# A change to a kernel

A Trainium2 kernel in Tile for eight cores. Each change is traced through the code before it is run; then its result is given, and at the end why.

## The inputs

From the reference program:

~~~python
kernel_name = 'mk_flamingo_gated_d1_seqx_r8_5dbd93'
~~~

The reference program's inputs, by name, type and shape, before any split over the cores:

~~~text
x: bfloat16 [8, 128, 256]
ctx_2048: bfloat16 [8, 128, 256]
g_xattn: bfloat16 [1]
g_ffn: bfloat16 [1]
L0_xattn_ssm_kernel: bfloat16 [16, 256]
L0_xattn_D: bfloat16 [16]
L0_ffn_w_norm: bfloat16 [256]
L0_ffn_w_router: bfloat16 [256, 32]
L0_ffn_w_gate: bfloat16 [32, 256, 176]
L0_ffn_w_up: bfloat16 [32, 256, 176]
L0_ffn_w_down: bfloat16 [32, 176, 256]
L0_ffn_sw_gate: bfloat16 [256, 704]
L0_ffn_sw_up: bfloat16 [256, 704]
L0_ffn_sw_down: bfloat16 [704, 256]
L0_ffn_w_shared_gate: bfloat16 [256, 1]
~~~

## The kernel

This version passes the check below.

~~~python
import numpy as np
import ml_dtypes
import concourse.bass as bass
from concourse import mybir
from concourse.libnrt import (
    PhysicalAddress,
    get_dma_mask_from_physical,
    logical_to_physical_core_id,
)
ACT = mybir.ActivationFunctionType
ALU = mybir.AluOpType
BF = mybir.dt.bfloat16
F32 = mybir.dt.float32
ALL8 = ("core_a", "core_b", "hbm")
NCORE = 8
P = 128
FR = mybir.dt.float32r
POOL = mybir.EngineType.Pool
SP = mybir.EngineType.SP
ACTE = mybir.EngineType.Activation
GROUP4 = ("core_b", "hbm")
def input_shard_spec():
    return {
        "x": (None, ALL8, None),
        "ctx_2048": (None, ALL8, None),
        "L0_xattn_ssm_kernel": (ALL8, None),
        "L0_xattn_D": (ALL8,),
        "L0_ffn_w_gate": (GROUP4, None, None),
        "L0_ffn_w_up": (GROUP4, None, None),
        "L0_ffn_w_down": (GROUP4, None, None),
    }
def _order_tables():
    b = np.arange(P) // 16
    r = np.arange(P) % 16
    before_b = b[:, None] < b[None, :]
    same_b = b[:, None] == b[None, :]
    before_r = r[:, None] < r[None, :]
    t = np.stack([before_b | (same_b & before_r), before_b | same_b, before_b], axis=1)
    return t.astype(np.float32).astype(ml_dtypes.bfloat16)
def kernel(tc, ins, outs):
    nc = tc.nc
    order_t = nc.inline_tensor(_order_tables(), name="order_tab")
    with (
        tc.sbuf_pool(name="sb", bufs=1) as sb,
        tc.psum_pool(name="ps", bufs=1) as ps,
        tc.tile_pool(name="dr", bufs=1, space=bass.MemoryType.DRAM) as dr,
    ):
        _body(tc, nc, ins, outs[0], sb, ps, order_t, dr)
def _arms(tc, engines):
    for arm in tc.SwitchCoreId(engines, n=128):
        chip = arm.logical - arm.logical % NCORE
        yield arm, arm.logical % NCORE, chip
def _to(arm, chip, rank):
    dst = logical_to_physical_core_id(chip + rank, arm.node_id_4)
    pa = PhysicalAddress.from_phys(dst)
    return pa, get_dma_mask_from_physical(arm.pa.phys, dst)
def _body(tc, nc, ins, out, sb, ps, order_t, dr):
    def S(shape, dt, name):
        return sb.tile(shape, dt, name=name)
    def bank(shape, dt=F32):
        return ps.tile(shape, dt, tag="bank", bufs=6, name="bank")
    def acc(shape, dt=F32):
        return ps.tile(shape, dt, tag="acc", bufs=2, name="acc")
    xin = S([P, 3, 2, P], BF, "xin")
    gm_all = S([P, NCORE, 64], BF, "gm_all")
    part_in = S([P, 3, 256], BF, "part_in")
    fin_dr = dr.tile([8, P, 256], BF, name="fin_dr")
    with tc.collective(
        replica_groups=[list(range(NCORE))],
        shared_outs=[xin[:], gm_all[:], part_in[:], fin_dr[:]],
        sems=4,
    ) as cc, tc.manual_schedule():
        _compute(tc, nc, ins, out, S, bank, acc, order_t, cc, xin, gm_all, part_in, fin_dr)
def _compute(tc, nc, ins, out, S, bank, acc, order_t, cc, xin, gm_all, part_in, fin_dr):
    s_x, s_g, s_p, s_f = cc.sems
    ksb = S([1, 2, P], BF, "ksb")
    d_sb = S([1, 2], BF, "d_sb")
    kpad = S([1, 2, 256], F32, "kpad")
    ctx_sb = S([P, 256], BF, "ctx_sb")
    x_sb = S([P, 256], BF, "x_sb")
    ta_bf = S([P, 2, P], BF, "ta_bf")
    ta = S([P, 2, P], FR, "ta")
    tb = S([P, 2, P], F32, "tb")
    ident = S([P, P], BF, "ident")
    identr = S([P, P], FR, "identr")
    ident32 = S([P, P], F32, "ident32")
    flip = S([P, P], BF, "flip")
    mhalf = S([P, 1], F32, "mhalf")
    warm = S([P, 512], BF, "warm")
    gts = S([P, 2], BF, "gts")
    tg = S([P, 2], F32, "tg")
    wn = S([P, 2], BF, "wn")
    wn32 = S([P, 2], F32, "wn32")
    wr = S([P, 2, 32], BF, "wr")
    wsg = S([P, 2, 1], BF, "wsg")
    rw = S([P, 2, 34], FR, "rw")
    order_sb = S([P, 3, P], BF, "order_sb")
    swg = S([P, 2, 704], BF, "swg")
    swu = S([P, 2, 704], BF, "swu")
    swd = S([P, 6, 256], BF, "swd")
    wg = S([P, 2, 8 * 176], BF, "wg")
    wu = S([P, 2, 8 * 176], BF, "wu")
    wd = S([P, 11, 256], BF, "wd")
    xT = S([P, 2, P], BF, "xT")
    xTr = S([P, 2, P], FR, "xTr")
    gm = S([P, 64], BF, "gm")
    part_out = S([P, 3, 256], BF, "part_out")
    fin = S([P, 256], BF, "fin")
    ksrc = ins["L0_xattn_ssm_kernel"]
    nc.sync.dma_start(out=ksb[:], in_=ksrc[:, 0:P].rearrange("(o h) l -> o h l", o=1))
    nc.scalar.dma_start(out=d_sb[:], in_=ins["L0_xattn_D"][:].rearrange("(o h) -> o h", o=1))
    nc.sync.dma_start(out=ctx_sb[:], in_=ins["ctx_2048"][:, :, :].rearrange("b r l -> (b r) l"))
    nc.scalar.dma_start(out=x_sb[:], in_=ins["x"][:, :, :].rearrange("b r l -> (b r) l"))
    k_ap = ksrc[:, :]
    nc.sync.dma_start(
        out=ta_bf[:], in_=bass.AP(k_ap.tensor, k_ap.offset + 1, [[1, P], [256, 2], [1, P]])
    )
    dum = S([1, 2], F32, "dum")
    nc.vector.memset(dum[:], 0.0)
    nc.scalar.activation(dum[:, 0:1], dum[:, 1:2], ACT.Tanh)
    nc.vector.memset(warm[:], 0.0)
    nc.vector.memset(kpad[:, :, 0:P], 0.0)
    nc.gpsimd.memset(ident32[:], 0.0)
    nc.gpsimd.affine_select(
        out=ident32[:], in_=ident32[:], compare_op=ALU.not_equal, fill=1.0, base=0,
        pattern=[[-1, P]], channel_multiplier=1,
    )
    nc.gpsimd.tensor_copy(ident[:], ident32[:])
    nc.gpsimd.memset(flip[:], 0.0)
    nc.gpsimd.affine_select(
        out=flip[:], in_=flip[:], compare_op=ALU.not_equal, fill=1.0, base=1 - P,
        pattern=[[1, P]], channel_multiplier=1,
    )
    nc.gpsimd.tensor_copy(identr[:], ident32[:])
    nc.gpsimd.memset(mhalf[:], -0.5)
    def warm_up(n):
        wp = acc([P, 512])
        for _ in range(n):
            nc.tensor.matmul(wp[:], lhsT=warm[:, 0:P], rhs=warm[:], start=True, stop=True)
    def rsqrt(v, mul, eps, nm):
        t = S([P, 1], F32, nm + "t")
        r = S([P, 1], F32, nm + "r")
        nc.gpsimd.tensor_scalar(t[:], v, mul, eps, ALU.mult, ALU.add)
        nc.gpsimd.tensor_tensor(r[:], t[:], mhalf[:], ALU.pow)
        return r
    nc.vector.tensor_copy(kpad[:, :, P:256], ksb[:])
    nc.vector.tensor_add(kpad[:, :, P], ksb[:, :, 0], d_sb[:])
    p_ap = kpad[:]
    for h, eng in enumerate((nc.scalar, nc.sync)):
        eng.dma_start(
            out=tb[:, h],
            in_=bass.AP(p_ap.tensor, p_ap.offset + P + 256 * h, [list(p_ap.ap[0]), [-1, P], [1, P]]),
        )
    for i, n in enumerate(("g_xattn", "g_ffn")):
        nc.sync.dma_start(out=gts[:, i : i + 1], in_=ins[n][:].partition_broadcast(P))
    nc.sync.dma_start(out=wn[:], in_=ins["L0_ffn_w_norm"][:].rearrange("(p k) -> p k", k=2))
    nc.sync.dma_start(out=wr[:], in_=ins["L0_ffn_w_router"][:, :].rearrange("(p k) e -> p k e", k=2))
    nc.sync.dma_start(out=wsg[:], in_=ins["L0_ffn_w_shared_gate"][:, :].rearrange("(p k) e -> p k e", k=2))
    for w, n in ((wg, "L0_ffn_w_gate"), (wu, "L0_ffn_w_up")):
        dst = w[:].rearrange("p k (e f) -> p k e f", f=176)
        s = ins[n][:, :, :].rearrange("e (p k) f -> p k e f", k=2)
        for k in range(2):
            nc.sync.dma_start(out=dst[:, k], in_=s[:, k])
    nc.sync.dma_start(out=order_sb[:], in_=order_t[:, :, :])
    warm_up(5)
    kT = S([P, 2, P], BF, "kT")
    ktp = bank([P, 2, P], BF)
    for mc in range(2):
        nc.tensor.transpose(ktp[:, mc], ctx_sb[:, mc * P : (mc + 1) * P], ident[:])
    nc.scalar.copy(kT[:], ktp[:])
    mvq = S([P, 2], F32, "mvq")
    stq = S([P, 6], F32, "stq")
    nc.vector.bn_stats(stq[:], x_sb[:])
    nc.vector.bn_aggr(mvq[:], stq[:])
    rq = rsqrt(mvq[:, 1:2], 1.0, 1e-5, "q")
    q_sb = S([P, 256], FR, "q_sb")
    tap = bank([P, 2, P])
    nc.tensor.matmul(tap[:], lhsT=flip[:], rhs=ta_bf[:], start=True, stop=True)
    nc.scalar.copy(ta[:], tap[:])
    kv = S([P, 2, 2, 512], FR, "kv")
    def products(eng, mc, h):
        kk = kT[:, mc].rearrange("p (b h i) -> p h b i", b=8, h=2)[:, h]
        eng.tensor_tensor(
            kv[:, mc, h].rearrange("p (b i j) -> p b i j", b=8, i=8),
            kk.unsqueeze(3).broadcast_to([P, 8, 8, 8]),
            kk.unsqueeze(2).broadcast_to([P, 8, 8, 8]),
            ALU.mult,
        )
    products(nc.vector, 0, 0)
    products(nc.gpsimd, 1, 0)
    products(nc.vector, 0, 1)
    nc.vector.tensor_scalar(q_sb[:], x_sb[:], mvq[:, 0:1], rq[:], ALU.subtract, ALU.mult)
    products(nc.vector, 1, 1)
    warm_up(4)
    qtp = bank([P, 2, P])
    for lc in range(2):
        nc.tensor.matmul(qtp[:, lc], lhsT=q_sb[:, lc * P : (lc + 1) * P], rhs=identr[:], start=True, stop=True)
    qT = S([P, 2, P], F32, "qT")
    nc.scalar.copy(qT[:], qtp[:])
    nc.scalar.activation(tg[:], gts[:], ACT.Tanh)
    nc.gpsimd.tensor_copy(wn32[:], wn[:])
    nc.gpsimd.tensor_copy(rw[:, :, 0:32], wr[:])
    nc.gpsimd.tensor_copy(rw[:, :, 32:33], wsg[:])
    nc.gpsimd.tensor_copy(rw[:, :, 33:34], wsg[:])
    warm_up(1)
    tbr = tb[:].bitcast(FR)
    z = S([P, 2, 8, P], FR, "z")
    yps = {}
    for lc, h in ((0, 0), (0, 1), (1, 0), (1, 1)):
        yp = yps[lc, h] = bank([P, 512])
        if lc == 0:
            nc.tensor.matmul(yp[:], lhsT=tbr[:, h], rhs=kv[:, 0, h], start=True, stop=True)
        else:
            nc.tensor.matmul(yp[:], lhsT=ta[:, h], rhs=kv[:, 0, h], start=True, stop=False)
            nc.tensor.matmul(yp[:], lhsT=tbr[:, h], rhs=kv[:, 1, h], start=False, stop=True)
    def times_q(lc, h, i0, i1):
        nc.vector.tensor_mul(
            z[:, lc].rearrange("p i (b h j) -> p h b i j", b=8, h=2)[:, h, :, i0:i1],
            yps[lc, h][:].rearrange("p (b i j) -> p b i j", b=8, i=8)[:, :, i0:i1],
            qT[:, lc].rearrange("p (b h i) -> p h b i", b=8, h=2)[:, h, :, i0:i1]
            .unsqueeze(3).broadcast_to([P, 8, i1 - i0, 8]),
        )
    x1 = S([P, 2, P], F32, "x1")
    st1 = S([P, 2, 6], F32, "st1")
    mv1 = S([P, 2], F32, "mv1")
    def residual(lc, xa):
        nc.vector.scalar_tensor_tensor(
            x1[:, lc], xa[:], tg[:, 0:1], x_sb[:, lc * P : (lc + 1) * P], ALU.mult, ALU.add
        )
        nc.vector.bn_stats(st1[:, lc], x1[:, lc])
    def sum_i(xa, lc, i0, i1):
        for i in range(i0, i1):
            nc.tensor.matmul(xa[:], lhsT=z[:, lc, i], rhs=identr[:], start=(i == 0), stop=(i == 7))
    xa0 = acc([P, P])
    xa1 = acc([P, P])
    times_q(0, 0, 0, 8)
    times_q(0, 1, 0, 8)
    sum_i(xa0, 0, 0, 8)
    times_q(1, 0, 0, 8)
    times_q(1, 1, 0, 4)
    sum_i(xa1, 1, 0, 4)
    times_q(1, 1, 4, 8)
    residual(0, xa0)
    sum_i(xa1, 1, 4, 8)
    residual(1, xa1)
    nc.vector.bn_aggr(mv1[:], st1[:])
    rs = rsqrt(mv1[:, 1:2], 1.0 + 1e-6, 1e-11, "s")
    x1f = x1[:].rearrange("p a l -> p (a l)")
    xc = S([P, 256], FR, "xc")
    diag = S([P, P], FR, "diag")
    nc.vector.tensor_scalar(xc[:], x1f, mv1[:, 0:1], None, ALU.subtract)
    nc.vector.tensor_scalar(diag[:], ident32[:], rs[:], None, ALU.mult)
    warm_up(2)
    for k in range(2):
        xnp = bank([P, P])
        nc.tensor.matmul(xnp[:], lhsT=xc[:, k::2], rhs=diag[:], start=True, stop=True)
        if k == 0:
            nc.scalar.activation(xT[:, k], xnp[:], ACT.Copy, scale=wn32[:, k : k + 1])
            xnp0 = xnp
        else:
            nc.vector.tensor_scalar(xT[:, k], xnp[:], wn32[:, k : k + 1], None, ALU.mult)
            nc.vector.tensor_scalar(xTr[:, 0], xnp0[:], wn32[:, 0:1], None, ALU.mult)
            nc.scalar.activation(xTr[:, k], xnp[:], ACT.Copy, scale=wn32[:, k : k + 1])
    for arm, me, chip in _arms(tc, [POOL]):
        for d in (1, 2, 3):
            pa, mask = _to(arm, chip, me ^ d)
            cc.remote_dma(
                xin[:, d - 1], xT[:], remote_sem=s_x, pid=pa.pnc, routing_id=pa.rid, dma_engine_mask=mask
            )
    cc.wait_inc(s_x, 48, acquire=[xin[:]])
    h_own = S([P, 11, P], BF, "h_own")
    hs_own = S([P, 11, P], BF, "hs_own")
    hs = S([P, 11, 384], BF, "hs")
    h1 = S([P, 11, 384], BF, "h1")
    hw_own = S([P, 11, P], BF, "hw_own")
    hw = S([P, 11, 384], BF, "hw")
    wbc = S([P, 4, P], BF, "wbc")
    owns = []
    def own_mm(s0, s1):
        gp = bank([P, s1 - s0, P])
        up = bank([P, s1 - s0, P])
        for w, dst in ((wg, gp), (wu, up)):
            for s in range(s0, s1):
                for k in range(2):
                    nc.tensor.matmul(
                        dst[:, s - s0], lhsT=w[:, k, s::11], rhs=xT[:, k], start=(k == 0), stop=(k == 1)
                    )
        owns.append((s0, s1, gp, up))
    def own_act(n):
        s0, s1, gp, up = owns[n]
        nc.scalar.activation(hs_own[:, s0:s1], gp[:], ACT.Silu)
        nc.vector.tensor_mul(h_own[:, s0:s1], up[:], hs_own[:, s0:s1])
    own_mm(0, 4)
    lg = acc([P, 34])
    for k in range(2):
        nc.tensor.matmul(lg[:], lhsT=xTr[:, k], rhs=rw[:, k], start=(k == 0), stop=(k == 1))
    own_mm(4, 8)
    own_mm(8, 11)
    lgs = S([P, 33], F32, "lgs")
    nc.vector.tensor_copy(lgs[:], lg[:, 0:33])
    top = S([P, 8], F32, "top")
    nc.vector.max(top[:], lgs[:, 0:32])
    nmax = S([P, 1], F32, "nmax")
    nc.vector.tensor_scalar(nmax[:], top[:, 0:1], -1.0, None, ALU.mult)
    msk = S([P, 32], F32, "msk")
    nc.vector.tensor_scalar(msk[:], lgs[:, 0:32], top[:, 3:4], None, ALU.is_ge)
    ex = S([P, 32], F32, "ex")
    zs = S([P, 1], F32, "zs")
    nc.scalar.activation(ex[:], lgs[:, 0:32], ACT.Exp, bias=nmax[:], accum_out=zs[:])
    eg = S([P, 1], F32, "eg")
    nc.scalar.activation(eg[:], lgs[:, 32:33], ACT.Exp, scale=-1.0)
    nc.vector.tensor_copy(gm[:, 32:64], msk[:])
    rz = S([P, 1], F32, "rz")
    nc.vector.reciprocal(rz[:], zs[:])
    nc.vector.scalar_tensor_tensor(gm[:, 0:32], ex[:], rz[:], msk[:], ALU.mult, ALU.mult)
    i_g = cc.remote_dma_broadcast_einops(gm_all[:], gm[:], remote_sem=s_g, repeat="R p f -> S p R f")
    cc.wait_inc(s_g, i_g, acquire=[gm_all[:]])
    for n in range(3):
        own_act(n)
    sg_tg = S([P, 1], F32, "sg_tg")
    nc.vector.tensor_scalar(eg[:], eg[:], 1.0, None, ALU.add)
    nc.vector.reciprocal(sg_tg[:], eg[:])
    r1 = rsqrt(mv1[:, 1:2], 1.0, 1e-5, "r1")
    r1t = S([P, 1], F32, "r1t")
    nc.gpsimd.tensor_mul(r1t[:], r1[:], tg[:, 1:2])
    nc.gpsimd.tensor_mul(sg_tg[:], sg_tg[:], tg[:, 1:2])
    base = S([P, 256], F32, "base")
    nc.gpsimd.tensor_scalar(base[:], x1f, mv1[:, 0:1], r1t[:], ALU.subtract, ALU.mult)
    nc.gpsimd.tensor_add(base[:], base[:], x1f)
    def gate_up(s):
        gp = bank([P, 3, P])
        up = bank([P, 3, P])
        for w, dst in ((wg, gp), (wu, up)):
            for k in range(2):
                nc.tensor.matmul(dst[:], lhsT=w[:, k, s::11], rhs=xin[:, :, k], start=(k == 0), stop=(k == 1))
        nc.scalar.activation(hs[:, s], gp[:].rearrange("p a t -> p (a t)"), ACT.Silu)
        nc.vector.tensor_mul(h1[:, s], up[:].rearrange("p a t -> p (a t)"), hs[:, s])
    def weigh(s, eng):
        eng.tensor_mul(hw[:, s], h1[:, s], wbc[:, 1:4].rearrange("p a t -> p (a t)"))
    for s in range(3):
        gate_up(s)
    pid = nc.vector.partition_id()
    e0 = 8 * (pid % 4)
    b0 = pid % 2
    b1 = (pid // 2) % 2
    half = (pid // 4) * 4
    slots = [pid, (pid // 2) * 2 + (1 - b0), half + (2 - 2 * b1) + b0, half + (2 - 2 * b1) + (1 - b0)]
    mine = S([P, 8, 8], BF, "mine")
    nc.vector.tensor_copy(mine[:], gm_all[:, :, 32:64][:, :, bass.ds(e0, 8)])
    pos = acc([P, 8, 8])
    mms = [(0, slice(0, 8), None)]
    mms += [(1, slice(c + 1, 8), c) for c in range(7)]
    mms += [(2, slice(0, c), c) for c in range(1, 8)]
    for n, (t, cols, c) in enumerate(mms):
        rhs = mine[:] if c is None else mine[:, c : c + 1].broadcast_to([P, cols.stop - cols.start, 8])
        nc.tensor.matmul(pos[:, cols], lhsT=order_sb[:, t], rhs=rhs, start=(n == 0), stop=(n == len(mms) - 1))
    gate_up(3)
    w_exp = S([P, 4, 8, 16], BF, "w_exp")
    gmf = gm_all[:].rearrange("p c e -> p (c e)")
    posf = pos[:].rearrange("p c e -> p (c e)")
    for d, c in enumerate(slots):
        nc.vector.scalar_tensor_tensor(
            w_exp[:, d],
            posf[:, bass.ds(c * 8, 8)].unsqueeze(2).broadcast_to([P, 8, 16]),
            128.0,
            gmf[:, bass.ds(c * 64 + e0, 8)].unsqueeze(2).broadcast_to([P, 8, 16]),
            ALU.is_lt,
            ALU.mult,
        )
    gate_up(4)
    wbp = acc([P, 4, P])
    for d in range(4):
        nc.tensor.matmul(
            wbp[:, d], lhsT=w_exp[:, d].rearrange("p e f -> p (e f)"), rhs=ident[:], start=True, stop=True
        )
    nc.scalar.copy(wbc[:], wbp[:])
    nc.gpsimd.memset(swd[0:64, 5, :], 0.0)
    nc.gpsimd.tensor_copy(swg[0:1, 0, 0:1], mine[0:1, 0, 0:1])
    nc.sync.dma_start(out=swg[:], in_=ins["L0_ffn_sw_gate"][:, :].rearrange("(p k) f -> p k f", k=2))
    nc.sync.dma_start(out=swu[:], in_=ins["L0_ffn_sw_up"][:, :].rearrange("(p k) f -> p k f", k=2))
    nc.sync.dma_start(
        out=wd[:],
        in_=ins["L0_ffn_w_down"][:, :, :].rearrange("e f c -> (e f) c").rearrange("(n s) c -> n s c", s=11),
    )
    sd = ins["L0_ffn_sw_down"]
    nc.sync.dma_start(out=swd[:, 0:5, :], in_=sd[0:640, :].rearrange("(s p) c -> p s c", p=P))
    nc.sync.dma_start(out=swd[64:128, 5, :], in_=sd[640:704, :])
    for s in range(5, 11):
        gate_up(s)
        weigh(s - 5, nc.gpsimd)
        if s >= 7:
            weigh(s - 1, nc.vector)
    weigh(10, nc.vector)
    sh = S([P, 6, P], BF, "sh")
    shg = S([P, 6, P], BF, "shg")
    def shared(c0, c1):
        gp = bank([P, c1 - c0, P])
        up = bank([P, c1 - c0, P])
        for w, dst in ((swg, gp), (swu, up)):
            for c in range(c0, c1):
                f0 = min(128 * c, 576)
                for k in range(2):
                    nc.tensor.matmul(
                        dst[:, c - c0], lhsT=w[:, k, f0 : f0 + P], rhs=xT[:, k], start=(k == 0), stop=(k == 1)
                    )
        nc.scalar.activation(shg[:, c0:c1], gp[:], ACT.Silu)
        nc.vector.tensor_mul(sh[:, c0:c1], up[:], shg[:, c0:c1])
    shared(0, 4)
    for d in (1, 2, 3):
        ap = acc([P, 256])
        for s in range(11):
            nc.tensor.matmul(
                ap[:], lhsT=hw[:, s, (d - 1) * P : d * P], rhs=wd[:, s], start=(s == 0), stop=(s == 10)
            )
        nc.scalar.copy(part_out[:, d - 1], ap[:])
        for arm, me, chip in _arms(tc, [POOL]):
            pa, mask = _to(arm, chip, me ^ d)
            cc.remote_dma(
                part_in[:, d - 1], part_out[:, d - 1], remote_sem=s_p,
                pid=pa.pnc, routing_id=pa.rid, dma_engine_mask=mask,
            )
    cc.wait_inc(s_p, 48, acquire=[part_in[:]])
    nc.vector.tensor_mul(hw_own[:], h_own[:], wbc[:, 0:1].broadcast_to([P, 11, P]))
    shared(4, 6)
    shp = acc([P, 256])
    for c in range(6):
        nc.tensor.matmul(shp[:], lhsT=sh[:, c], rhs=swd[:, c], start=(c == 0), stop=(c == 5))
    nc.vector.scalar_tensor_tensor(base[:], shp[:], sg_tg[:], base[:], ALU.mult, ALU.add)
    acco = acc([P, 256])
    for s in range(11):
        nc.tensor.matmul(acco[:], lhsT=hw_own[:, s], rhs=wd[:, s], start=(s == 0), stop=False)
    for d in range(3):
        nc.tensor.matmul(acco[:], lhsT=ident[:], rhs=part_in[:, d], start=False, stop=(d == 2))
    nc.vector.scalar_tensor_tensor(fin[:], acco[:], tg[:, 1:2], base[:], ALU.mult, ALU.add)
    for arm, me, chip in _arms(tc, [POOL, SP]):
        pa, mask = _to(arm, chip, 0)
        cc.remote_dma(
            fin_dr[:, 16 * me : 16 * me + 16, :], fin[:], remote_sem=s_f,
            pid=pa.pnc, routing_id=pa.rid, dma_engine_mask=mask,
        )
        if me == 0:
            n = sum(
                get_dma_mask_from_physical(
                    logical_to_physical_core_id(chip + r, arm.node_id_4), arm.pa.phys
                ).bit_count()
                for r in range(NCORE)
            )
            cc.wait_inc(s_f, n, acquire=[fin_dr[:]])
            nc.sync.dma_start(out=out[:, :, :], in_=fin_dr[:])
~~~

## The check

Each version is built for the chip and then run in the instruction-level simulator with its race detector on. The run must end, and the outputs must be finite and agree with the reference within bounds. A version can fail by a data race, a semaphore race, a deadlock, NaN or inf, wrong values, a read of memory that it has not written, or a refusal by the build. The simulator fills memory that was never written with NaN and refuses most reads of bytes that still belong to an earlier tile. Tile gives a tile its slot at its first write; tiles of one tag take their slots in the order in which the code first writes them, while other ready work may be reordered; a deadlock over slots is found when the kernel is built.

## Change 1, to the kernel above

~~~diff
--- before.py
+++ after.py
@@ -86,6 +86,7 @@
     ident32 = S([P, P], F32, "ident32")
     flip = S([P, P], BF, "flip")
     mhalf = S([P, 1], F32, "mhalf")
+    euler = S([P, 33], F32, "euler")
     warm = S([P, 512], BF, "warm")
     gts = S([P, 2], BF, "gts")
     tg = S([P, 2], F32, "tg")
@@ -111,13 +112,25 @@
     nc.scalar.dma_start(out=d_sb[:], in_=ins["L0_xattn_D"][:].rearrange("(o h) -> o h", o=1))
     nc.sync.dma_start(out=ctx_sb[:], in_=ins["ctx_2048"][:, :, :].rearrange("b r l -> (b r) l"))
     nc.scalar.dma_start(out=x_sb[:], in_=ins["x"][:, :, :].rearrange("b r l -> (b r) l"))
+    wsrc = [
+        (w[:].rearrange("p k (e f) -> p k e f", f=176)[:, k], ins[n][:, :, :].rearrange("e (p k) f -> p k e f", k=2)[:, k])
+        for w, n in ((wg, "L0_ffn_w_gate"), (wu, "L0_ffn_w_up"))
+        for k in range(2)
+    ]
+    nc.sync.dma_start(out=wsrc[0][0][:, 0:4], in_=wsrc[0][1][:, 0:4])
     k_ap = ksrc[:, :]
     nc.sync.dma_start(
         out=ta_bf[:], in_=bass.AP(k_ap.tensor, k_ap.offset + 1, [[1, P], [256, 2], [1, P]])
     )
+    pid = nc.vector.partition_id()
+    e0 = 8 * (pid % 4)
+    b0 = pid % 2
+    b1 = (pid // 2) % 2
+    half = (pid // 4) * 4
+    slots = [pid, (pid // 2) * 2 + (1 - b0), half + (2 - 2 * b1) + b0, half + (2 - 2 * b1) + (1 - b0)]
     dum = S([1, 2], F32, "dum")
     nc.vector.memset(dum[:], 0.0)
-    nc.scalar.activation(dum[:, 0:1], dum[:, 1:2], ACT.Tanh)
+    nc.scalar.activation(dum[:, 0:1], dum[:, 1:2], ACT.Silu)
     nc.vector.memset(warm[:], 0.0)
     nc.vector.memset(kpad[:, :, 0:P], 0.0)
     nc.gpsimd.memset(ident32[:], 0.0)
@@ -133,36 +146,34 @@
     )
     nc.gpsimd.tensor_copy(identr[:], ident32[:])
     nc.gpsimd.memset(mhalf[:], -0.5)
+    nc.gpsimd.memset(euler[:], float(np.e))
     def warm_up(n):
         wp = acc([P, 512])
         for _ in range(n):
             nc.tensor.matmul(wp[:], lhsT=warm[:, 0:P], rhs=warm[:], start=True, stop=True)
-    def rsqrt(v, mul, eps, nm):
-        t = S([P, 1], F32, nm + "t")
+    def rsqrt(v, eps, nm):
         r = S([P, 1], F32, nm + "r")
-        nc.gpsimd.tensor_scalar(t[:], v, mul, eps, ALU.mult, ALU.add)
-        nc.gpsimd.tensor_tensor(r[:], t[:], mhalf[:], ALU.pow)
+        nc.gpsimd.tensor_scalar(r[:], v, eps, -0.5, ALU.add, ALU.pow)
         return r
     nc.vector.tensor_copy(kpad[:, :, P:256], ksb[:])
     nc.vector.tensor_add(kpad[:, :, P], ksb[:, :, 0], d_sb[:])
     p_ap = kpad[:]
-    for h, eng in enumerate((nc.scalar, nc.sync)):
-        eng.dma_start(
+    for h in range(2):
+        nc.sync.dma_start(
             out=tb[:, h],
             in_=bass.AP(p_ap.tensor, p_ap.offset + P + 256 * h, [list(p_ap.ap[0]), [-1, P], [1, P]]),
         )
+    nc.sync.dma_start(out=wsrc[0][0][:, 4:8], in_=wsrc[0][1][:, 4:8])
+    nc.sync.dma_start(out=wsrc[1][0], in_=wsrc[1][1])
     for i, n in enumerate(("g_xattn", "g_ffn")):
         nc.sync.dma_start(out=gts[:, i : i + 1], in_=ins[n][:].partition_broadcast(P))
+    nc.sync.dma_start(out=wsrc[2][0], in_=wsrc[2][1])
     nc.sync.dma_start(out=wn[:], in_=ins["L0_ffn_w_norm"][:].rearrange("(p k) -> p k", k=2))
     nc.sync.dma_start(out=wr[:], in_=ins["L0_ffn_w_router"][:, :].rearrange("(p k) e -> p k e", k=2))
     nc.sync.dma_start(out=wsg[:], in_=ins["L0_ffn_w_shared_gate"][:, :].rearrange("(p k) e -> p k e", k=2))
-    for w, n in ((wg, "L0_ffn_w_gate"), (wu, "L0_ffn_w_up")):
-        dst = w[:].rearrange("p k (e f) -> p k e f", f=176)
-        s = ins[n][:, :, :].rearrange("e (p k) f -> p k e f", k=2)
-        for k in range(2):
-            nc.sync.dma_start(out=dst[:, k], in_=s[:, k])
+    nc.sync.dma_start(out=wsrc[3][0], in_=wsrc[3][1])
     nc.sync.dma_start(out=order_sb[:], in_=order_t[:, :, :])
-    warm_up(5)
+    warm_up(6)
     kT = S([P, 2, P], BF, "kT")
     ktp = bank([P, 2, P], BF)
     for mc in range(2):
@@ -172,9 +183,10 @@
     stq = S([P, 6], F32, "stq")
     nc.vector.bn_stats(stq[:], x_sb[:])
     nc.vector.bn_aggr(mvq[:], stq[:])
-    rq = rsqrt(mvq[:, 1:2], 1.0, 1e-5, "q")
+    rq = rsqrt(mvq[:, 1:2], 1e-5, "q")
     q_sb = S([P, 256], FR, "q_sb")
     tap = bank([P, 2, P])
+    warm_up(2)
     nc.tensor.matmul(tap[:], lhsT=flip[:], rhs=ta_bf[:], start=True, stop=True)
     nc.scalar.copy(ta[:], tap[:])
     kv = S([P, 2, 2, 512], FR, "kv")
@@ -191,7 +203,7 @@
     products(nc.vector, 0, 1)
     nc.vector.tensor_scalar(q_sb[:], x_sb[:], mvq[:, 0:1], rq[:], ALU.subtract, ALU.mult)
     products(nc.vector, 1, 1)
-    warm_up(4)
+    warm_up(6)
     qtp = bank([P, 2, P])
     for lc in range(2):
         nc.tensor.matmul(qtp[:, lc], lhsT=q_sb[:, lc * P : (lc + 1) * P], rhs=identr[:], start=True, stop=True)
@@ -202,7 +214,7 @@
     nc.gpsimd.tensor_copy(rw[:, :, 0:32], wr[:])
     nc.gpsimd.tensor_copy(rw[:, :, 32:33], wsg[:])
     nc.gpsimd.tensor_copy(rw[:, :, 33:34], wsg[:])
-    warm_up(1)
+    warm_up(2)
     tbr = tb[:].bitcast(FR)
     z = S([P, 2, 8, P], FR, "z")
     yps = {}
@@ -244,13 +256,13 @@
     sum_i(xa1, 1, 4, 8)
     residual(1, xa1)
     nc.vector.bn_aggr(mv1[:], st1[:])
-    rs = rsqrt(mv1[:, 1:2], 1.0 + 1e-6, 1e-11, "s")
+    rs = rsqrt(mv1[:, 1:2], 1e-11 / (1.0 + 1e-6), "s")
     x1f = x1[:].rearrange("p a l -> p (a l)")
     xc = S([P, 256], FR, "xc")
     diag = S([P, P], FR, "diag")
     nc.vector.tensor_scalar(xc[:], x1f, mv1[:, 0:1], None, ALU.subtract)
-    nc.vector.tensor_scalar(diag[:], ident32[:], rs[:], None, ALU.mult)
-    warm_up(2)
+    nc.vector.tensor_scalar(diag[:], ident32[:], rs[:], (1.0 + 1e-6) ** -0.5, ALU.mult, ALU.mult)
+    warm_up(6)
     for k in range(2):
         xnp = bank([P, P])
         nc.tensor.matmul(xnp[:], lhsT=xc[:, k::2], rhs=diag[:], start=True, stop=True)
@@ -275,52 +287,49 @@
     hw_own = S([P, 11, P], BF, "hw_own")
     hw = S([P, 11, 384], BF, "hw")
     wbc = S([P, 4, P], BF, "wbc")
-    owns = []
-    def own_mm(s0, s1):
-        gp = bank([P, s1 - s0, P])
-        up = bank([P, s1 - s0, P])
-        for w, dst in ((wg, gp), (wu, up)):
-            for s in range(s0, s1):
-                for k in range(2):
-                    nc.tensor.matmul(
-                        dst[:, s - s0], lhsT=w[:, k, s::11], rhs=xT[:, k], start=(k == 0), stop=(k == 1)
-                    )
-        owns.append((s0, s1, gp, up))
-    def own_act(n):
-        s0, s1, gp, up = owns[n]
-        nc.scalar.activation(hs_own[:, s0:s1], gp[:], ACT.Silu)
-        nc.vector.tensor_mul(h_own[:, s0:s1], up[:], hs_own[:, s0:s1])
-    own_mm(0, 4)
+    def own_mm(w, s0, s1):
+        dst = bank([P, s1 - s0, P])
+        for s in range(s0, s1):
+            for k in range(2):
+                nc.tensor.matmul(
+                    dst[:, s - s0], lhsT=w[:, k, s::11], rhs=xT[:, k], start=(k == 0), stop=(k == 1)
+                )
+        return dst
+    cuts = ((0, 4), (4, 8), (8, 11))
+    own_g = [own_mm(wg, 0, 4)]
     lg = acc([P, 34])
     for k in range(2):
         nc.tensor.matmul(lg[:], lhsT=xTr[:, k], rhs=rw[:, k], start=(k == 0), stop=(k == 1))
-    own_mm(4, 8)
-    own_mm(8, 11)
+    own_g += [own_mm(wg, *c) for c in cuts[1:]]
+    own_u = [own_mm(wu, *c) for c in cuts]
+    for (s0, s1), gp in zip(cuts, own_g):
+        nc.scalar.activation(hs_own[:, s0:s1], gp[:], ACT.Silu)
     lgs = S([P, 33], F32, "lgs")
     nc.vector.tensor_copy(lgs[:], lg[:, 0:33])
     top = S([P, 8], F32, "top")
     nc.vector.max(top[:], lgs[:, 0:32])
-    nmax = S([P, 1], F32, "nmax")
-    nc.vector.tensor_scalar(nmax[:], top[:, 0:1], -1.0, None, ALU.mult)
+    arg = S([P, 33], F32, "arg")
+    nc.vector.tensor_scalar(arg[:, 32:33], lgs[:, 32:33], -1.0, None, ALU.mult)
+    nc.vector.tensor_scalar(arg[:, 0:32], lgs[:, 0:32], top[:, 0:1], None, ALU.subtract)
+    ex = S([P, 33], F32, "ex")
+    nc.gpsimd.tensor_tensor(ex[:], euler[:], arg[:], ALU.pow)
     msk = S([P, 32], F32, "msk")
     nc.vector.tensor_scalar(msk[:], lgs[:, 0:32], top[:, 3:4], None, ALU.is_ge)
-    ex = S([P, 32], F32, "ex")
+    nc.vector.tensor_copy(gm[:, 32:64], msk[:])
     zs = S([P, 1], F32, "zs")
-    nc.scalar.activation(ex[:], lgs[:, 0:32], ACT.Exp, bias=nmax[:], accum_out=zs[:])
-    eg = S([P, 1], F32, "eg")
-    nc.scalar.activation(eg[:], lgs[:, 32:33], ACT.Exp, scale=-1.0)
-    nc.vector.tensor_copy(gm[:, 32:64], msk[:])
+    nc.vector.reduce_sum(zs[:], ex[:, 0:32], axis=mybir.AxisListType.X)
     rz = S([P, 1], F32, "rz")
     nc.vector.reciprocal(rz[:], zs[:])
-    nc.vector.scalar_tensor_tensor(gm[:, 0:32], ex[:], rz[:], msk[:], ALU.mult, ALU.mult)
+    nc.vector.scalar_tensor_tensor(gm[:, 0:32], ex[:, 0:32], rz[:], msk[:], ALU.mult, ALU.mult)
     i_g = cc.remote_dma_broadcast_einops(gm_all[:], gm[:], remote_sem=s_g, repeat="R p f -> S p R f")
     cc.wait_inc(s_g, i_g, acquire=[gm_all[:]])
-    for n in range(3):
-        own_act(n)
+    for (s0, s1), up in zip(cuts, own_u):
+        nc.vector.tensor_mul(h_own[:, s0:s1], up[:], hs_own[:, s0:s1])
+    eg = S([P, 1], F32, "eg")
     sg_tg = S([P, 1], F32, "sg_tg")
-    nc.vector.tensor_scalar(eg[:], eg[:], 1.0, None, ALU.add)
+    nc.gpsimd.tensor_scalar(eg[:], ex[:, 32:33], 1.0, None, ALU.add)
     nc.vector.reciprocal(sg_tg[:], eg[:])
-    r1 = rsqrt(mv1[:, 1:2], 1.0, 1e-5, "r1")
+    r1 = rsqrt(mv1[:, 1:2], 1e-5, "r1")
     r1t = S([P, 1], F32, "r1t")
     nc.gpsimd.tensor_mul(r1t[:], r1[:], tg[:, 1:2])
     nc.gpsimd.tensor_mul(sg_tg[:], sg_tg[:], tg[:, 1:2])
@@ -339,12 +348,6 @@
         eng.tensor_mul(hw[:, s], h1[:, s], wbc[:, 1:4].rearrange("p a t -> p (a t)"))
     for s in range(3):
         gate_up(s)
-    pid = nc.vector.partition_id()
-    e0 = 8 * (pid % 4)
-    b0 = pid % 2
-    b1 = (pid // 2) % 2
-    half = (pid // 4) * 4
-    slots = [pid, (pid // 2) * 2 + (1 - b0), half + (2 - 2 * b1) + b0, half + (2 - 2 * b1) + (1 - b0)]
     mine = S([P, 8, 8], BF, "mine")
     nc.vector.tensor_copy(mine[:], gm_all[:, :, 32:64][:, :, bass.ds(e0, 8)])
     pos = acc([P, 8, 8])
~~~

### Trace

1. The hunks in order.
 - New `euler` [P,33] F32 in SBUF.
 - `wsrc` holds four (destination, source) pairs for `wg`/`wu`; the first DMA takes experts 0:4. `pid` and `slots` move to the front. The dummy activation becomes Silu.
 - `euler` memset on Pool. `rsqrt` becomes one Pool `tensor_scalar` with add, pow. Both `tb` DMAs go to sync. The weight DMAs are spread out. `warm_up` counts change.
 - A new `warm_up(2)` after `tap`; counts 4 to 6 and 1 to 2.
 - `rs` loses its factor, which moves into `diag`; `warm_up(2)` becomes 6.
 - `own_mm` handles one weight, with tag "bank", all gates first and then all ups. The three Silus move ahead of the router.
 - Exp on ACT becomes Pool pow into `ex` [P,33]; `zs` comes from `reduce_sum`; `nmax` is gone; `eg` is computed on Pool.
 - The old `pid` block is removed.

2. Weight coverage. `w[:].rearrange("p k (e f) -> p k e f", f=176)[:, k]` has shape [128, 8, 176], and the source `[:, k]` has the same shape. The list order is wg k0, wg k1, wu k0, wu k1. Index 0 is sent as `[:, 0:4]` and `[:, 4:8]`, and indices 1, 2 and 3 whole. All 2 x 1408 columns of both tensors are written once. Their first reader is `own_mm(wg, 0, 4)`, with columns `s::11` spanning all eight experts, so it depends on both pieces. `wg`, `wu` and `ins` exist where `wsrc` is built. No byte is left unwritten.

3. Could the two `tb` DMAs on sync block something they need? They need `kpad`, written by DVE from `ksb` (the first sync DMA) and `d_sb` (on ACT's queue). Both loads are issued earlier. The weight pieces queued behind are not inputs of `kpad`. The pair writes disjoint `tb[:, 0]` and `tb[:, 1]`. The wait is one way.

4. `rsqrt`: `nc.gpsimd.tensor_scalar(r[:], v, eps, -0.5, ALU.add, ALU.pow)`. The replaced call had the order out, in, scalar, scalar, op, op, so this computes (v+eps)^-0.5. Operands are SBUF `mvq`/`mv1` columns, so no PSUM reaches Pool. The Trainium skill does not say whether pow is allowed as the second op; the old code used `ALU.pow` on this engine in `tensor_tensor`. For "q" and "r1", multiplying by 1.0 is dropped without effect. For "s", old (v*(1+1e-6)+1e-11)^-0.5 equals (1+1e-6)^-0.5 * (v+1e-11/(1+1e-6))^-0.5. The second factor is `rs`; the first is the immediate in `diag`. The algebra matches. The names "qr", "sr" and "r1r" stay distinct, and `mhalf` is merely unread.

5. Acc slots, two in all. Each `warm_up` takes one tile however many matmuls it issues, and nobody reads it. Added counts inside a call take no slot; only the new `warm_up(2)` adds a tile. It comes after the first one and before `xa0`, so only warm tiles are live. Later, `xa0` and `xa1` are followed by `warm_up(6)`, which needs the slot freed by `residual(0, xa0)`. That DVE work depends only on earlier work, the `sum_i` matmuls among it. Then `lg` needs `xa1` freed by `residual(1)`, also earlier. `pos` and `wbp` follow once `lgs` has been copied. No circular wait. Writing zeros with start=True touches only the warm tile's own bank.

6. Bank slots, six. Allocations are ktp, tap, qtp, four yps, xnp0, xnp1, then g0, g1, g2, u0, u1, u2: numbers 0 to 14. g0 (9) to g2 (11) follow releases of yps 3 to 5, read by `times_q`. u0 (12) follows yps 6; u1 (13) needs xnp0 freed, which its ACT read and `xTr[:, 0]` on DVE do before the own block; u2 (14) likewise needs xnp1. Next `gate_up(0)` needs two slots: g0 and g1 go free at their Silus. These are first on ACT now and need only PE gates. `gate_up(1)` can take g2 and u0; u0 is freed by the first `h_own` multiply.

7. Is that multiply reachable? On DVE it follows `reduce_sum`, `reciprocal` and the `gm` write, hence Pool's `ex`. `ex` needs `arg`, from `lgs`, from `lg`, whose matmuls sit between g0 and g1 on PE. None needs `gate_up`. Could Pool's `ex` be stuck after `cc.wait_inc(s_x, 48...)`? Every core sends its three `xT` copies before that wait and those need nothing that comes after it, so the increments arrive. `gm` is then broadcast, before the `s_g` wait. The loop does not close. Largest own tile is 4*128 fp32 = 2048 bytes, one bank. In each bank, a 512-byte slice finishes k=0 then k=1 before the next slice starts, so clearing bits with start does no harm, by the zero-region rule on the PSUM page of the Trainium skill.

8. Router values. `arg[:, 0:32]` is logits minus `top[:, 0:1]`, at most 0; `arg[:, 32:33]` is minus the gate logit. `ex = euler ** arg` gives exp(l-max) and exp(-g). Both inputs are full [128,33] fp32, written by Pool memset and DVE. The base is positive, so pow cannot yield NaN; fp32 rounding of e gives relative error near 3e-8 times the exponent. `zs` sums columns 0:32 only, as `accum_out` did. `eg = ex[:, 32:33] + 1`, then its reciprocal is the sigmoid. The mask uses unchanged logits, so the top-4 choice does not move. The sum is fp32.

9. Ordering of new accesses. `eg` is written by Pool and read by DVE; `ex` by Pool, read by DVE and Pool. Tracked tiles give these semaphores. Pool to Pool accesses stay on the same partitions, thus the same Q7 core. Could ACT Silu and DVE meet in a bank? gp is read by ACT alone and up by DVE alone.

10. `pid` on DVE: all its uses (`mine`, `w_exp`) are on DVE, after the new position. The expressions are identical, and the values stay live longer. No other DVE register use is printed; `_arms` switches on POOL and SP. Silu(0) in `dum` is finite and reads memset bytes.

11. Space: `euler`, the wider `ex`, and `arg` add under 300 bytes per partition; growth is small.

12. No step leaves a fault. The riskiest new access is DVE's read of `ex`, produced by Pool pow before the broadcast, closed by `nc.gpsimd.tensor_tensor(ex[:], euler[:], arg[:], ALU.pow)` being fed only from earlier work. The residual doubt is the build's acceptance of add followed by pow on Pool. The forecast is a pass.

Verdict before the run: it passes the check (chance of passing: 88 in 100).

### Result

The version was refused by the build.

~~~text
AssertionError: tensor_scalar on nc.gpsimd: op0=add and op1=pow must each be one of bypass, add, subtract, mult, max, min, is_equal, is_gt, is_ge, is_le, is_lt, the Pool engine's TENSOR_SCALAR op set (neuron-cc: NCC_IXCG966 "Instruction engine check failed (Pool)"; a bit-vector op pair is a Vector-engine-only form there, NCC_IBIR766). not_equal and the bit-vector ops run on nc.vector.tensor_scalar; divide, pow, mod and abs_max on neither engine's tensor_scalar
~~~

## Trying a fix

The message refuses `tensor_scalar` on `nc.gpsimd` with op0=add and op1=pow: its list for the Pool engine includes add but not pow, and it says that pow is allowed on neither engine's `tensor_scalar`. Change 1 set this off in `rsqrt`, where it folded two instructions into `nc.gpsimd.tensor_scalar(r[:], v, eps, -0.5, ALU.add, ALU.pow)`. All three calls, for "q", "s" and "r1", reach that line. Steps 4 and 12 only doubted it. The passing kernel took its power with `tensor_tensor` and `mhalf`, which is still filled with -0.5. A repair can supply that form after the add. Moving the call to `nc.vector` would not help. No other printed `tensor_scalar` uses pow; `ex` already takes its power with `tensor_tensor`.

~~~diff
--- before.py
+++ after.py
@@ -154,5 +154,6 @@
     def rsqrt(v, eps, nm):
         r = S([P, 1], F32, nm + "r")
-        nc.gpsimd.tensor_scalar(r[:], v, eps, -0.5, ALU.add, ALU.pow)
+        nc.gpsimd.tensor_scalar(r[:], v, eps, None, ALU.add)
+        nc.gpsimd.tensor_tensor(r[:], r[:], mhalf[:], ALU.pow)
         return r
     nc.vector.tensor_copy(kpad[:, :, P:256], ksb[:])
~~~

The add alone is in the permitted set, and the power takes the form that the passing kernel used, so the refusal should go. `r` is rewritten in place at the same element, as `base` already is, and no space is added. `mhalf` is written before the first call. The value stays (v+eps)^-0.5. What remains is a fault that the early refusal hid, in the slots, in the pow over 33 columns or in the moved `pid`; steps 5 to 10 found none. Chance of passing: 88 in 100.

The patched version passed the check.

The run confirms that the build accepts the add alone followed by the `tensor_tensor` power, and that `ex` over 33 columns and the moved `pid` pass the check with it; the patched version was not run on a chip. The patch cures the fault for the check. It gives up only the fusion into one instruction inside `rsqrt`: `t`, the multiply and the folded factor in `diag` stay as change 1 made them.

## Why change 1 failed

The deciding rule comes from the build's message: both ops of a Pool `tensor_scalar` must belong to that instruction's own op set. Before the change, `rsqrt` gave it only `ALU.mult, ALU.add` and left the power to a `tensor_tensor` with `mhalf`. The power was accepted there because that is a different instruction, not because Pool accepts `ALU.pow` everywhere.

On a chip. The build refuses this version, so no program exists and nothing reaches a chip.

The trace in hindsight. Step 4 is where the trace goes wrong. It quotes the deciding call, takes it to compute (v+eps)^-0.5, and supports the power with the old use of `ALU.pow` in `tensor_tensor`. Acceptance in one instruction was thus counted in favour of another. From there it checked only the algebra, and step 12 kept the question as residual doubt beside a chance of 88. Its opening sentence, that no step leaves a fault, is false, and so is its forecast of a pass.

The printed code gave a hint. In the old `rsqrt` the mult and the add already filled both ops of the Pool `tensor_scalar`, so the power needed a second instruction in any case. That instruction was a `tensor_tensor` with a constant tile `mhalf`, where a `tensor_scalar` with the immediate -0.5 would have needed no such tile. The op list itself appears only in the message, so the code showed a sign, not proof.

The passing run of the patched version bears out the rest of the forecast. Step 6's slot count holds: `u1` and `u2`, numbers 13 and 14 with six slots, follow numbers 7 and 8, which are the two `xnp` tiles. Step 9 also holds for the full-height tiles it names, where each Q7 core reads only what it wrote.

To carry over. When a change fuses two Pool instructions into one `tensor_scalar`, check each op against the set allowed for that instruction; `ALU.pow` accepted in a Pool `tensor_tensor` says nothing about `tensor_scalar`.
